# Bias additions of the attention projection and the expert output moved from GpSimd arithmetic to accumulating DMAs

A Trainium2 kernel in raw Bass, reviewed for correctness before it was run.

## The reference

~~~python
import numpy as np
import jax
import jax.numpy as jnp
def _softmax(x, axis=-1):
    return jax.nn.softmax(x, axis=axis)
def _gelu(x):
    return jax.nn.gelu(x, approximate=True)
def _silu(x):
    return jax.nn.silu(x)
def _sigmoid(x):
    return jax.nn.sigmoid(x)
def _layernorm(x, axis=-1, eps=1e-05):
    m = jnp.mean(x, axis=axis, keepdims=True)
    v = jnp.var(x, axis=axis, keepdims=True)
    return (x - m) / jnp.sqrt(v + eps)
def _scatter_add(tgt, idx, src, axis=0):
    return tgt.at[idx].add(src)
def _segment_sum(src, seg, n):
    return jax.ops.segment_sum(src, seg, n)
kernel_name = 'mk_decoder_postln_d1_seqx_r2_14f615'
def setup_inputs(seed: int=0):
    np.random.seed(seed)
    _w = jnp.asarray
    def _rec_inputs():
        import jax
        import jax.numpy as jnp
        _rk = jax.random.key(seed)
        x = -0.000125 + 0.9999 * jax.random.normal(jax.random.fold_in(_rk, 1), (16, 512, 512), jnp.float32)
        _lenS = 512 - jax.random.randint(jax.random.fold_in(_rk, 7), (16,), 0, max(1, 512 // 4) + 1, jnp.int32)
        _lenS2 = 512 - jax.random.randint(jax.random.fold_in(_rk, 8), (16,), 0, max(1, 512 // 4) + 1, jnp.int32)
        _ctx_1024P = jax.random.normal(jax.random.fold_in(_rk, 11), (16, 16, 512), jnp.float32)
        _ctx_1024c = jax.random.dirichlet(jax.random.fold_in(_rk, 511), 0.3 * jnp.ones((16,), jnp.float32), (16, 512))
        _ctx_1024t = jnp.einsum('bsk,bkd->bsd', _ctx_1024c, _ctx_1024P)
        _ctx_1024t = _ctx_1024t * jax.lax.rsqrt(jnp.mean(jnp.square(_ctx_1024t)) + 1e-12) * 0.953939
        ctx_1024 = -1.52775e-05 + 0.999936 * (_ctx_1024t + 0.3 * jax.random.normal(jax.random.fold_in(_rk, 611), (16, 512, 512), jnp.float32))
        return (x, ctx_1024)
    x, ctx_1024 = _rec_inputs()
    def _L0_attn_setup():
        import jax, jax.numpy as jnp
        import numpy as np
        N_EMBD = 512
        N_HEAD = 16
        HEAD_SIZE = N_EMBD // N_HEAD
        B, T = (8, 2048)
        EPS = 0.001
        key = jax.random.key(seed)
        k1, k2, k3 = jax.random.split(key, 3)
        x = jax.random.normal(k1, (B, T, N_EMBD), dtype=jnp.float32)
        Wqkv = jax.random.normal(k2, (3 * N_EMBD, N_EMBD), dtype=jnp.float32) * 0.02
        bqkv = jnp.zeros((3 * N_EMBD,), dtype=jnp.float32)
        Wproj = jax.random.normal(k3, (N_EMBD, N_EMBD), dtype=jnp.float32) * 0.02
        bproj = jnp.zeros((N_EMBD,), dtype=jnp.float32)
        scale = jnp.asarray(1.0 / np.sqrt(HEAD_SIZE), dtype=jnp.float32)
        return {'x': x, 'Wqkv': Wqkv, 'bqkv': bqkv, 'Wproj': Wproj, 'bproj': bproj, 'scale': scale}
    _L0_attn_all = _L0_attn_setup()
    _L0_attn_in = {k: v for k, v in _L0_attn_all.items() if k in ('Wqkv', 'bqkv', 'Wproj', 'bproj', 'scale')}
    del _L0_attn_all
    def _L0_xattn_setup():
        import jax, jax.numpy as jnp
        import numpy as np
        N_HEADS = 4
        IN_FEATURES = 512
        def _channel_attention(qm, km, vm, scale):
            b, n, c = qm.shape
            d = c // N_HEADS
            qh = qm.reshape(b, n, N_HEADS, d).transpose(0, 2, 3, 1)
            kh = km.reshape(b, n, N_HEADS, d).transpose(0, 2, 3, 1)
            vh = vm.reshape(b, n, N_HEADS, d).transpose(0, 2, 3, 1)
            scores = jnp.einsum('bhdn,bhen->bhde', qh, kh) * scale
            attn = jax.nn.softmax(scores, axis=-1)
            out = jnp.einsum('bhde,bhen->bhdn', attn, vh)
            return out.transpose(0, 3, 1, 2).reshape(b, n, c)
        key = jax.random.key(seed)
        ks = jax.random.split(key, 20)
        B, HW, C = (2, 8192, 512)
        inp = {'q': jax.random.normal(ks[0], (B, HW, C), dtype=jnp.float32), 'k': jax.random.normal(ks[1], (B, HW, C), dtype=jnp.float32), 'v': jax.random.normal(ks[2], (B, HW, C), dtype=jnp.float32)}
        names = ['wqg', 'bqg', 'wkg', 'bkg', 'wvg', 'bvg', 'wql', 'bql', 'wkl', 'bkl', 'wvl', 'bvl', 'wp', 'bp']
        for i, n in enumerate(names):
            inp[n] = jax.random.normal(ks[3 + i], (C,), dtype=jnp.float32)
        return inp
    _L0_xattn_all = _L0_xattn_setup()
    _L0_xattn_in = {k: v for k, v in _L0_xattn_all.items() if k in ('wqg', 'bqg', 'wkg', 'bkg', 'wvg', 'bvg', 'wql', 'bql', 'wkl', 'bkl', 'wvl', 'bvl', 'wp', 'bp')}
    del _L0_xattn_all
    def _L0_ffn_setup():
        import jax, jax.numpy as jnp
        import numpy as np
        D_MODEL = 512
        D_FF = 2048
        NUM_EXPERTS = 8
        B, N = (16, 512)
        key = jax.random.key(seed)
        ks = jax.random.split(key, 7)
        s_in = 1.0 / np.sqrt(D_MODEL)
        s_ff = 1.0 / np.sqrt(D_FF)
        return {'x': jax.random.normal(ks[0], (B, N, D_MODEL), dtype=jnp.float32), 'Wr': jax.random.uniform(ks[1], (D_MODEL, NUM_EXPERTS), jnp.float32, -s_in, s_in), 'br': jax.random.uniform(ks[2], (NUM_EXPERTS,), jnp.float32, -s_in, s_in), 'W1': jax.random.uniform(ks[3], (NUM_EXPERTS, D_MODEL, D_FF), jnp.float32, -s_in, s_in), 'b1': jax.random.uniform(ks[4], (NUM_EXPERTS, D_FF), jnp.float32, -s_in, s_in), 'W2': jax.random.uniform(ks[5], (NUM_EXPERTS, D_FF, D_MODEL), jnp.float32, -s_ff, s_ff), 'b2': jax.random.uniform(ks[6], (NUM_EXPERTS, D_MODEL), jnp.float32, -s_ff, s_ff)}
    _L0_ffn_all = _L0_ffn_setup()
    _L0_ffn_in = {k: v for k, v in _L0_ffn_all.items() if k in ('Wr', 'br', 'W1', 'b1', 'W2', 'b2')}
    del _L0_ffn_all
    return {'x': x, 'ctx_1024': ctx_1024, 'L0_attn_Wqkv': _L0_attn_in['Wqkv'], 'L0_attn_bqkv': _L0_attn_in['bqkv'], 'L0_attn_Wproj': _L0_attn_in['Wproj'], 'L0_attn_bproj': _L0_attn_in['bproj'], 'L0_attn_scale': _L0_attn_in['scale'], 'L0_xattn_wqg': _L0_xattn_in['wqg'], 'L0_xattn_bqg': _L0_xattn_in['bqg'], 'L0_xattn_wkg': _L0_xattn_in['wkg'], 'L0_xattn_bkg': _L0_xattn_in['bkg'], 'L0_xattn_wvg': _L0_xattn_in['wvg'], 'L0_xattn_bvg': _L0_xattn_in['bvg'], 'L0_xattn_wql': _L0_xattn_in['wql'], 'L0_xattn_bql': _L0_xattn_in['bql'], 'L0_xattn_wkl': _L0_xattn_in['wkl'], 'L0_xattn_bkl': _L0_xattn_in['bkl'], 'L0_xattn_wvl': _L0_xattn_in['wvl'], 'L0_xattn_bvl': _L0_xattn_in['bvl'], 'L0_xattn_wp': _L0_xattn_in['wp'], 'L0_xattn_bp': _L0_xattn_in['bp'], 'L0_ffn_Wr': _L0_ffn_in['Wr'], 'L0_ffn_br': _L0_ffn_in['br'], 'L0_ffn_W1': _L0_ffn_in['W1'], 'L0_ffn_b1': _L0_ffn_in['b1'], 'L0_ffn_W2': _L0_ffn_in['W2'], 'L0_ffn_b2': _L0_ffn_in['b2']}
def reference(x, ctx_1024, L0_attn_Wqkv, L0_attn_bqkv, L0_attn_Wproj, L0_attn_bproj, L0_attn_scale, L0_xattn_wqg, L0_xattn_bqg, L0_xattn_wkg, L0_xattn_bkg, L0_xattn_wvg, L0_xattn_bvg, L0_xattn_wql, L0_xattn_bql, L0_xattn_wkl, L0_xattn_bkl, L0_xattn_wvl, L0_xattn_bvl, L0_xattn_wp, L0_xattn_bp, L0_ffn_Wr, L0_ffn_br, L0_ffn_W1, L0_ffn_b1, L0_ffn_W2, L0_ffn_b2):
    import jax
    import jax.numpy as jnp
    def _L0_attn_ref(x, Wqkv, bqkv, Wproj, bproj, scale):
        import jax, jax.numpy as jnp
        import numpy as np
        N_EMBD = 512
        N_HEAD = 16
        HEAD_SIZE = N_EMBD // N_HEAD
        B, T = (8, 2048)
        EPS = 0.001
        Bsz, Tlen, C = x.shape
        H, D = (N_HEAD, HEAD_SIZE)
        qkv = jnp.einsum('btc,ec->bte', x, Wqkv) + bqkv
        q, k, v = jnp.split(qkv, 3, axis=-1)
        q = q.reshape(Bsz, Tlen, H, D) * scale
        k = k.reshape(Bsz, Tlen, H, D) * scale
        v = v.reshape(Bsz, Tlen, H, D)
        q = jax.nn.elu(q) + 1.0
        k = jax.nn.elu(k) + 1.0
        kv = k * v
        k_cumsum = jnp.cumsum(k, axis=1)
        kv_cumsum = jnp.cumsum(kv, axis=1)
        denom = jnp.einsum('bthd,bthd->bth', q, k_cumsum)
        denom = jnp.clip(denom, EPS, None)[..., None]
        y = q * kv_cumsum / denom
        y = y.reshape(Bsz, Tlen, C)
        return jnp.einsum('btc,ec->bte', y, Wproj) + bproj
    def _L0_xattn_ref(q, k, v, wqg, bqg, wkg, bkg, wvg, bvg, wql, bql, wkl, bkl, wvl, bvl, wp, bp):
        import jax, jax.numpy as jnp
        import numpy as np
        N_HEADS = 4
        IN_FEATURES = 512
        def _channel_attention(qm, km, vm, scale):
            b, n, c = qm.shape
            d = c // N_HEADS
            qh = qm.reshape(b, n, N_HEADS, d).transpose(0, 2, 3, 1)
            kh = km.reshape(b, n, N_HEADS, d).transpose(0, 2, 3, 1)
            vh = vm.reshape(b, n, N_HEADS, d).transpose(0, 2, 3, 1)
            scores = jnp.einsum('bhdn,bhen->bhde', qh, kh) * scale
            attn = jax.nn.softmax(scores, axis=-1)
            out = jnp.einsum('bhde,bhen->bhdn', attn, vh)
            return out.transpose(0, 3, 1, 2).reshape(b, n, c)
        scale = IN_FEATURES ** (-0.5)
        att_global = _channel_attention(q * wqg + bqg, k * wkg + bkg, v * wvg + bvg, scale)
        att_local = _channel_attention(q * wql + bql, k * wkl + bkl, v * wvl + bvl, scale)
        att = att_global + att_local
        return 2.0 * att * wp + bp
    def _L0_ffn_ref(x, Wr, br, W1, b1, W2, b2):
        import jax, jax.numpy as jnp
        import numpy as np
        D_MODEL = 512
        D_FF = 2048
        NUM_EXPERTS = 8
        B, N = (16, 512)
        scores = jnp.einsum('bh,he->be', x.mean(axis=1), Wr) + br
        top1 = jnp.argmax(scores, axis=-1)
        w1 = W1[top1]
        c1 = b1[top1]
        w2 = W2[top1]
        c2 = b2[top1]
        h = jax.nn.relu(jnp.einsum('bnh,bhf->bnf', x, w1) + c1[:, None, :])
        out = jnp.einsum('bnf,bfh->bnh', h, w2) + c2[:, None, :]
        return out
    x = _layernorm(x + _L0_attn_ref(x, L0_attn_Wqkv, L0_attn_bqkv, L0_attn_Wproj, L0_attn_bproj, L0_attn_scale), axis=-1)
    x = _layernorm(x + _L0_xattn_ref(x, ctx_1024, ctx_1024, L0_xattn_wqg, L0_xattn_bqg, L0_xattn_wkg, L0_xattn_bkg, L0_xattn_wvg, L0_xattn_bvg, L0_xattn_wql, L0_xattn_bql, L0_xattn_wkl, L0_xattn_bkl, L0_xattn_wvl, L0_xattn_bvl, L0_xattn_wp, L0_xattn_bp), axis=-1)
    x = _layernorm(x + _L0_ffn_ref(x, L0_ffn_Wr, L0_ffn_br, L0_ffn_W1, L0_ffn_b1, L0_ffn_W2, L0_ffn_b2), axis=-1)
    return x
_drawn_inputs = setup_inputs
def setup_inputs(seed=0):
    import zlib
    import numpy as np
    out = dict(_drawn_inputs(seed))
    spreads = {'L0_attn_bqkv': (0.0, 0.8), 'L0_attn_bproj': (0.0, 0.1)}
    factors = {'L0_attn_Wqkv': 8.0, 'L0_attn_Wproj': 8.0, 'L0_ffn_b1': 5.453, 'L0_ffn_b2': 4.437}
    for name, (base, spread) in spreads.items():
        noise = np.random.default_rng([zlib.crc32(name.encode()), seed]).standard_normal(out[name].shape)
        drawn = base * np.exp(spread * noise) if base else spread * noise
        out[name] = jnp.asarray(drawn.astype(out[name].dtype))
    for name, factor in factors.items():
        out[name] = (out[name] * factor).astype(out[name].dtype)
    return out
~~~

## The kernel before

This version passed the check below.

Parts that the change does not touch are left out, as marked.

~~~python
import concourse.bass as bass
from concourse import mybir
from contextlib import ExitStack
F32 = mybir.dt.float32
F32R = mybir.dt.float32r
U32 = mybir.dt.uint32
ALU = mybir.AluOpType
ACT = mybir.ActivationFunctionType
AX = mybir.AxisListType
P = 128
NB = 16
T = 512
C = 512
CC = C // P
TT = T // P
HD = 32
NH = C // HD
XH = 4
DFF = 2048
FC = DFF // P
NE = 8
SEG = P // TT
SUM = 32
EPS_DEN = 0.001
EPS_LN = 1e-05
XSCALE = float(C) ** -0.5
HALVES = 2 * FC
JOBS = 3 * CC
NQ = 3
NR = 2
NW = 3
NX = 4
JOB_AT = [4 * cc + n for cc in range(CC) for n in range(3)]
# ... lines 34 to 40 left out
def build(nc, d, out):
    wq_dram = nc.dram_tensor("wq_scratch", [JOBS, P, 2 * CC * P], F32, kind="Internal").ap()
    with ExitStack() as ctx:
        def sb(name, shape, dt=F32):
            return ctx.enter_context(nc.sbuf_tensor(name, shape, dt))
        def sem(name):
            return ctx.enter_context(nc.semaphore(name))
        wq = sb("wq", [P, NQ, 2, CC, P], F32R)
        wp_hi, wp_lo = sb("wp_hi", [P, CC, C], F32R), sb("wp_lo", [P, CC, C], F32R)
        raw = sb("raw", [P, NR, 2 * C])
        we_hi, we_lo = sb("we_hi", [P, NW, 2 * C], F32R), sb("we_lo", [P, NW, 2 * C], F32R)
        raw_q = raw[:, :, :].rearrange("p r (s n) -> p (r s) n", s=2)
        xT_raw = sb("xT_raw", [P, CC, T])
        qk = xT_raw
        xT_hi, xT_lo = sb("xT_hi", [P, CC, T], F32R), sb("xT_lo", [P, CC, T], F32R)
        y_hi, y_lo = xT_hi, xT_lo
        x2T_hi, x2T_lo = sb("x2T_hi", [P, CC, T], F32R), sb("x2T_lo", [P, CC, T], F32R)
        h_hi, h_lo = sb("h_hi", [P, 2, T], F32R), sb("h_lo", [P, 2, T], F32R)
        hid = sb("hid", [P, 2, T])
        rden_all = sb("rden_all", [P, T], F32R)
        head_all = sb("head_all", [P, CC, P], F32R)
        X = [sb(f"x{n}", [P, TT, C]) for n in range(NX)]
        ctx_tok = sb("ctx_tok", [P, TT, C])
        y = ctx_tok
        ctx_T = sb("ctx_T", [P, CC, T])
        e_f, r_f = sb("e_f", [P, T]), sb("r_f", [P, T])
        k_sum, kv_sum, q = sb("k_sum", [P, T]), sb("kv_sum", [P, T]), sb("q", [P, T])
        rows = sb("rows", [P, 9, C])
        WKG, BKG, WKL, BKL, WVG, BVG, WVL, BVL, BPROJ = range(9)
        c_sb = sb("c_sb", [P, XH, P])
        diag = sb("diag", [P, XH, P])
        s_a, a_v = sb("s_a", [P, 2, XH, P]), sb("a_v", [P, 2, XH, P])
        aT = sb("aT", [P, XH, P])
        const_b = sb("const_b", [P, C])
        x_sum = sb("x_sum", [P, C])
        b2 = sb("b2", [P, 1, C])
        ident, ones = sb("ident", [P, P]), sb("ones", [P, P])
        head_sum = sb("head_sum", [P, CC, SEG])
        den, rden = sb("den", [P, P], F32R), sb("rden", [P, P])
        junk_v = sb("junk_v", [P, 2, P])
        cols = sb("cols", [P, 6, XH])
        WQG, BQG, WQL, BQL, WP, BP = range(6)
        b_qkv, sb_qkv = sb("b_qkv", [P, 3 * CC]), sb("sb_qkv", [P, 3 * CC])
        scale = sb("scale", [P, 1])
        wr, br = sb("wr", [P, CC, NE]), sb("br", [1, NE])
        low_rows = sb("low_rows", [P, 1])
        half, ln_eps, minus = (sb(n, [P, TT]) for n in ("half", "ln_eps", "minus"))
        nbq, wp2 = sb("nbq", [P, 2, XH]), sb("wp2", [P, XH])
        c_col = sb("c_col", [P, XH])
        s_x, s_q = sb("s_x", [P, XH]), sb("s_q", [P, 2, XH])
        neg_max, neg_scaled, e_sum, e_rec, e_rec2, k_const = (
            sb(n, [P, 2, XH]) for n in ("neg_max", "neg_scaled", "e_sum", "e_rec", "e_rec2", "k_const"))
        k_all, k_all2 = sb("k_all", [P, XH]), sb("k_all2", [P, XH])
        m_col = sb("m_col", [P, CC])
        logits, top, found = sb("logits", [1, NE]), sb("top", [1, NE]), sb("found", [1, NE], U32)
        idx = sb("idx", [1, NB], U32)
        b1 = sb("b1", [P, 2, FC])
        stats, mv = sb("stats", [P, 3, TT, 6]), sb("mv", [P, 3, TT, 2])
        var_e, rstd, m_r, shift = (sb(n, [P, 3, TT]) for n in ("var_e", "rstd", "m_r", "shift"))
        M0, M1, M2, H_PS = (ctx.enter_context(nc.psum_tensor(n, [P, 512], F32)) for n in ("m0", "m1", "m2", "h_ps"))
        acc = [ctx.enter_context(nc.psum_tensor(f"acc{t}", [P, C], F32)) for t in range(TT)]
        AB = [M0, M1]
        den_ps = M0[:, 0:P]
        by_head = M2[:, :].rearrange("p (h e) -> p h e", h=XH)
        col_ps = M2[:, 0:XH * SUM].rearrange("p (h e) -> p h e", h=XH)
        route_ps = M2[0:1, 0:NE]
        TR_BANK = [M2, M0, M1, M2]
        made, masks_done, preset = sem("made"), sem("masks_done"), sem("preset")
        small_in, consts_in = sem("small_in"), sem("consts_in")
        rq_in = [sem(f"rq_in{s}") for s in range(4)]
        wp_in, wphi_done, wplo_done = sem("wp_in"), sem("wphi_done"), sem("wplo_done")
# ... lines 112 to 117 left out
        ek_done, eq_done = sem("ek_done"), sem("eq_done")
        k_done, kv_done, kc_done = sem("k_done"), sem("kv_done"), sem("kc_done")
        kvc_done, q_done, qk_done, num_done = sem("kvc_done"), sem("q_done"), sem("qk_done"), sem("num_done")
        den_mm, den_max, rden_done, rall_done, rb_mm = (sem(n) for n in ("den_mm", "den_max", "rden_done", "rall_done", "rb_mm"))
        y_done, yhi_done, ylo_done = sem("y_done"), sem("yhi_done"), sem("ylo_done")
        proj_mm, xb_done, res1_done = sem("proj_mm"), sem("xb_done"), sem("res1_done")
        st_done = [sem(f"st{n}_done") for n in range(3)]
        mv_done = [sem(f"mv{n}_done") for n in range(3)]
        ve_done = [sem(f"ve{n}_done") for n in range(3)]
        rstd_done = [sem(f"rstd{n}_done") for n in range(3)]
        mr_done = [sem(f"mr{n}_done") for n in range(3)]
        shift_done = [sem(f"shift{n}_done") for n in range(3)]
        x1_done, x2_done, norm_done = sem("x1_done"), sem("x2_done"), sem("norm_done")
        g_mm, sx_mm, c_mm, cb_done = sem("g_mm"), sem("sx_mm"), sem("c_mm"), sem("cb_done")
        csum_done, diag_done, sx_done, sq_done = sem("csum_done"), sem("diag_done"), sem("sx_done"), sem("sq_done")
        sc_done, max_done, nmax_done, exp_done = sem("sc_done"), sem("max_done"), sem("nmax_done"), sem("exp_done")
        rec_done, rec2_done, av_done = sem("rec_done"), sem("rec2_done"), sem("av_done")
        asum_done, kall_done, kall2_done, diag2_done = (sem(n) for n in ("asum_done", "kall_done", "kall2_done", "diag2_done"))
        aT_mm, kb_mm, aT_done, kb_done, x1c_done = (sem(n) for n in ("aT_mm", "kb_mm", "aT_done", "kb_done", "x1c_done"))
        out_mm, res2_done = sem("out_mm"), sem("res2_done")
        xsum_done, x2sum_done = sem("xsum_done"), sem("x2sum_done")
        mean_mm, mcol_done, route_mm, logit_done, top_done, found_done, idx_done = (
            sem(n) for n in ("mean_mm", "mcol_done", "route_mm", "logit_done", "top_done", "found_done", "idx_done"))
        tr_mm, x2hi_done, x2lo_done = sem("tr_mm"), sem("x2hi_done"), sem("x2lo_done")
        we_in = [sem(f"we_in{s}") for s in range(NR)]
        b1_in, b2_in = [sem("b1_in0"), sem("b1_in1")], sem("b2_in")
        whi_done, wlo_done = sem("whi_done"), sem("wlo_done")
        up_mm, h_done, hhi_done, hlo_done, down_mm, acc_mm = (
            sem(n) for n in ("up_mm", "h_done", "hhi_done", "hlo_done", "down_mm", "acc_mm"))
        b2_done, res3_done, stored = sem("b2_done"), sem("res3_done"), sem("stored")
        JOB_MM = (k_mm, v_mm, q_mm)
        block = ctx.enter_context(nc.Block())
        MADE = 12 + 5 * TT
        head_mask = s_a[:, 0, :, :]
        zeros = s_a[:, 1, :, :].rearrange("p h e -> p (h e)")
        @block.sync
        def _(sp):
            def load_raw(j):
                if j >= 4:
                    sp.wait_ge(wqlo_done, j - 3)
                sp.dma_start(raw_q[:, j % 4, :], d["w_qkv"][j]).then_inc(rq_in[j % 4], 16)
            def store_job(j):
                sp.wait_ge(wqhi_done, j + 1)
                sp.wait_ge(wqlo_done, j + 1)
                sp.dma_start(wq_dram[j], wq[:, j % NQ, :, :, :].rearrange("p s t n -> p (s t n)").bitcast(F32)).then_inc(wq_st[j % NQ], 16)
            def load_job(a, j):
                if (due := upto(a, CC, j // 3) if j >= NQ else upto(a - 1, CC, CC)) is not None:
                    sp.wait_ge(JOB_MM[j % NQ], due)
                if a == 1:
                    sp.wait_ge(wq_st[j % NQ], 16 * CC)
                sp.dma_start(wq[:, j % NQ, :, :, :].rearrange("p s t n -> p (s t n)").bitcast(F32), wq_dram[j]).then_inc(wq_in[j % NQ], 16)
            sp.dma_start(xT_raw[:, :, :], d["xT"][0]).then_inc(xT_in, 16)
            for j in range(3):
                load_raw(j)
            sp.dma_start(cols[:, :, :], d["cols"]).then_inc(small_in, 16)
            sp.dma_start(b_qkv[:, :], d["b_qkv"]).then_inc(small_in, 16)
            sp.dma_start(scale[:, :], d["scale"].broadcast_to([P, 1])).then_inc(small_in, 16)
            load_raw(3)
            sp.dma_start(rows[:, :, :], d["rows"].broadcast_to([P, 9, C])).then_inc(consts_in, 16)
            sp.dma_start(wr[:, :, :], d["wr"]).then_inc(consts_in, 16)
            sp.dma_start(br[:, :], d["br"]).then_inc(consts_in, 16)
            sp.dma_start(X[NX - 1][:, :, :].rearrange("p t n -> p (t n)"), d["w_proj"]).then_inc(wp_in, 16)
            for i in range(NB + 4):
                a, c, e, b, z = stages(i)
                for h in range(HALVES):
                    if h in JOB_AT:
                        j = JOB_AT.index(h)
                        if i == 0:
                            store_job(j)
                            if j + 4 < JOBS:
                                load_raw(j + 4)
                        if i > 0 and inside(a) and j + NQ < JOBS:
                            load_job(a, j + NQ)
                        if inside(a + 1) and j + NQ >= JOBS:
                            load_job(a + 1, j + NQ - JOBS)
                    if h == 11 and inside(z):
                        sp.wait_ge(norm_done, TT * z + TT)
                        sp.dma_start(out[z], X[z % NX][:, :, :]).then_inc(stored, 16)
                    if h == 15 and inside(a):
                        if (due := upto(z, 16, 16)) is not None:
                            sp.wait_ge(stored, due)
                        if a == NX - 1:
                            sp.wait_ge(wplo_done, 1)
                        sp.dma_start(X[a % NX][:, :, :], d["x_tok"][a]).then_inc(xtok_in, 16)
                    if h == 18 and inside(a + 1):
                        sp.wait_ge(den_mm, a + 1)
                        sp.dma_start(xT_raw[:, :, :], d["xT"][a + 1]).then_inc(xT_in, 16)
                    if h == 23 and inside(a):
                        sp.wait_ge(yhi_done, CC * a + CC)
                        sp.wait_ge(ylo_done, CC * a + CC)
                        sp.dma_start(ctx_tok[:, :, :], d["ctx_tok"][a]).then_inc(ctx_in, 16)
                    if h == 26 and inside(a):
                        if (due := upto(c, TT, TT)) is not None:
                            sp.wait_ge(out_mm, due)
                        if (due := upto(c, XH, XH)) is not None:
                            sp.wait_ge(csum_done, due)
                        sp.dma_start(ctx_T[:, :, :], d["ctxT"][a]).then_inc(ctxT_in, 16)
                    if h == 26 and inside(e):
                        sp.wait_ge(idx_done, e + 1)
                        expert = sp.value_load(idx[0:1, e:e + 1], min_val=0, max_val=NE - 1)
                        if (due := upto(e - 2, FC, FC)) is not None:
                            sp.wait_ge(h_done, due)
                        sp.dma_start(b1[:, e % 2, :], d["b1"][bass.ds(expert, 1)].rearrange("a p f -> p (a f)")).then_inc(b1_in[e % 2], 16)
                        if (due := upto(e - 1, 1, 1)) is not None:
                            sp.wait_ge(b2_done, due)
                        sp.dma_start(b2[:, 0, :], d["b2"][bass.ds(expert, 1), :].broadcast_to([P, C])).then_inc(b2_in, 16)
                    g = FC * b + h // 2 + 3
                    if h % 2 == 1 and 0 <= g < NB * FC:
                        if g >= NR:
                            sp.wait_ge(wlo_done, g - NR + 1)
                        sp.dma_start(raw[:, g % NR, :],
                                     d["w12"][bass.ds(expert, 1), g % FC].rearrange("a p n -> p (a n)")).then_inc(we_in[g % NR], 16)
            sp.wait_ge(stored, 16 * NB)
        @block.gpsimd
        def _(pool):
            for m, value in ((ident, 0.0), (ones, 1.0), (half, -0.5), (ln_eps, EPS_LN), (minus, -1.0), (low_rows, 0.0)):
                pool.memset(m[:, :], value).then_inc(made, 1)
            pool.memset(head_sum[:, :, :], 1.0).then_inc(made, 1)
            pool.memset(head_mask, 1.0).then_inc(made, 1)
            pool.memset(zeros, 0.0).then_inc(made, 1)
            twice = head_sum[:, :, :].rearrange("p t (r h) -> p t r h", r=2)
            masks = [(ident[:, :], ALU.not_equal, 1.0, 0, [[-1, P]], 1),
                     (twice, ALU.is_ge, 0.0, 0, [[P, CC], [0, 2], [-HD, NH]], 1),
                     (twice, ALU.is_ge, 0.0, HD - 1, [[-P, CC], [0, 2], [HD, NH]], -1)]
            for s in range(TT):
                rows_s = slice(s * SEG, s * SEG + SEG)
                part = head_mask[rows_s]
                masks += [(part, ALU.is_ge, 0.0, -C + HD - 1, [[-P, CC], [-1, P]], HD),
                          (part, ALU.is_ge, 1.0, -1, [[-P, CC], [-1, P]], HD),
                          (part, ALU.is_ge, 0.0, HD - 1, [[-P, CC], [-1, P]], HD),
                          (part, ALU.is_ge, 0.0, C, [[P, CC], [1, P]], -HD),
# ... lines 249 to 253 left out
            pool.wait_ge(made, MADE)
            pool.wait_ge(consts_in, 16 * 3)
            def rstd_of(n, b):
                pool.wait_ge(mv_done[n], TT * b + TT)
                if (due := upto(b - 1, TT, TT)) is not None:
                    pool.wait_ge((x1_done, x2_done, norm_done)[n], due)
                pool.tensor_tensor(var_e[:, n, :], mv[:, n, :, 1], ln_eps[:, :], ALU.add).then_inc(ve_done[n], 1)
                pool.wait_ge(ve_done[n], b + 1)
                pool.tensor_tensor(rstd[:, n, :], var_e[:, n, :], half[:, :], ALU.pow).then_inc(rstd_done[n], 1)
                pool.wait_ge(rstd_done[n], b + 1)
                pool.tensor_tensor(m_r[:, n, :], mv[:, n, :, 0], rstd[:, n, :], ALU.mult).then_inc(mr_done[n], 1)
                pool.wait_ge(mr_done[n], b + 1)
                pool.tensor_tensor(shift[:, n, :], m_r[:, n, :], minus[:, :], ALU.mult).then_inc(shift_done[n], 1)
            def tile_sum(b, done):
                x = X[b % NX]
                pool.tensor_tensor(x_sum[:, :], x[:, 0, :], x[:, 1, :], ALU.add).then_inc(done, 1)
                for t in range(2, TT):
                    pool.wait_ge(done, (TT - 1) * b + t - 1)
                    pool.tensor_tensor(x_sum[:, :], x_sum[:, :], x[:, t, :], ALU.add).then_inc(done, 1)
            def diagonal(col, done):
                pool.tensor_tensor(diag[:, :, :], ident[:, :].unsqueeze(1).broadcast_to([P, XH, P]),
                                   col[:, :].unsqueeze(2).broadcast_to([P, XH, P]), ALU.mult).then_inc(done, 1)
            for i in range(NB + 4):
                a, c, e, b, z = stages(i)
                if inside(b):
                    pool.wait_ge(tr_mm, CC * b + CC)
                    pool.wait_ge(b2_in, 16 * b + 16)
                    pool.tensor_tensor(X[b % NX][:, :, :], X[b % NX][:, :, :],
                                       b2[:, 0:1, :].broadcast_to([P, TT, C]), ALU.add).then_inc(b2_done, 1)
                if inside(c):
                    pool.wait_ge(csum_done, XH * c + XH)
                    if (due := upto(c - 1, 1, 1)) is not None:
                        pool.wait_ge(kb_mm, due)
                    diagonal(c_col, diag_done)
                if inside(e):
                    pool.wait_ge(x2_done, TT * e + TT)
                    if (due := upto(c, 1, 1)) is not None:
                        pool.wait_ge(sx_mm, due)
                    tile_sum(e, x2sum_done)
                if inside(z):
                    rstd_of(2, z)
                if inside(a):
                    pool.wait_ge(xtok_in, 16 * a + 16)
                    pool.tensor_tensor(X[a % NX][:, :, :], X[a % NX][:, :, :],
                                       rows[:, BPROJ:BPROJ + 1, :].broadcast_to([P, TT, C]), ALU.add).then_inc(xb_done, 1)
                if inside(c):
                    pool.wait_ge(kall2_done, c + 1)
                    pool.wait_ge(c_mm, c + 1)
                    diagonal(k_all2, diag2_done)
                    pool.wait_ge(kb_done, c + 1)
                    pool.wait_ge(g_mm, c + 1)
                    pool.wait_ge(xsum_done, (TT - 1) * c + TT - 1)
                    for t in range(TT):
                        pool.tensor_tensor(X[c % NX][:, t, :], X[c % NX][:, t, :], const_b[:, :], ALU.add).then_inc(x1c_done, 1)
                    rstd_of(1, c)
                if inside(a):
                    rstd_of(0, a)
                    pool.wait_ge(x1_done, TT * a + TT)
                    if (due := upto(e, 1, 1)) is not None:
                        pool.wait_ge(mean_mm, due)
                    if (due := upto(c, 1, 1)) is not None:
                        pool.wait_ge(sx_mm, due)
                    tile_sum(a, xsum_done)
        @block.scalar
        def _(act):
            def split_job(j):
                act.wait_ge(rq_in[j % 4], 16 * (j // 4) + 16)
                if j >= NQ:
                    act.wait_ge(JOB_MM[j % NQ], j // NQ)
                    act.wait_ge(wq_st[j % NQ], 16 * (j // NQ))
# ... lines 324 to 341 left out
            def normalise(n, b):
                act.wait_ge(shift_done[n], b + 1)
                x = X[b % NX]
                for t in range(TT):
                    act.activation(x[:, t, :], x[:, t, :], ACT.Identity, bias=shift[:, n, t:t + 1],
# ... lines 347 to 367 left out
            def hidden(b, f):
                n = FC * b + f
                act.wait_ge(up_mm, n + 1)
                if f == 0:
                    act.wait_ge(b1_in[b % 2], 16 * (b // 2) + 16)
                if n >= 2:
                    act.wait_ge(hlo_done, n - 1)
# ... lines 375 to 379 left out
            def mix(i, h):
# ... lines 381 to 425 left out
                if h == 16 and i == 0:
                    act.wait_ge(wp_in, 16)
                    act.activation(wp_hi[:, :, :].rearrange("p t n -> p (t n)"),
                                   X[NX - 1][:, :, :].rearrange("p t n -> p (t n)"), ACT.Copy).then_inc(wphi_done, 1)
                    act.wait_ge(made, MADE)
                    act.activation(head_all[:, :, :], head_mask, ACT.Copy).then_inc(masks_done, 1)
# ... lines 432 to 476 left out
        def _(dve):
# ... lines 478 to 488 left out
            def keys(a, cc):
                dve.wait_ge(ek_done, 2 * CC * a + 2 * cc + 2)
                if (due := upto(a, CC, cc)) is not None:
                    dve.wait_ge(qk_done, due)
                dve.scalar_tensor_tensor(k_sum[:, :], e_f[:, :], 1.0, r_f[:, :], ALU.min, ALU.add).then_inc(k_done, 1)
            def values(a, cc):
                dve.wait_ge(v_mm, CC * a + cc + 1)
# ... lines 496 to 498 left out
                dve.scalar_tensor_tensor(kv_sum[:, :], AB[(3 * cc + 1) % 2][:, :], b_qkv[:, 2 * CC + cc:2 * CC + cc + 1],
                                         k_sum[:, :], ALU.add, ALU.mult).then_inc(kv_done, 1)
                dve.wait_ge(kv_done, CC * a + cc + 1)
                dve.tensor_tensor_scan(k_sum[:, :], k_sum[:, :], k_sum[:, :], 0.0, ALU.add, ALU.bypass).then_inc(kc_done, 1)
                dve.tensor_tensor_scan(kv_sum[:, :], kv_sum[:, :], kv_sum[:, :], 0.0, ALU.add, ALU.bypass).then_inc(kvc_done, 1)
            def queries(a, cc):
                dve.wait_ge(eq_done, 2 * CC * a + 2 * cc + 2)
                if (due := upto(a, CC, cc)) is not None:
                    dve.wait_ge(num_done, due)
                dve.scalar_tensor_tensor(q[:, :], e_f[:, :], 1.0, r_f[:, :], ALU.min, ALU.add).then_inc(q_done, 1)
                dve.wait_ge(q_done, CC * a + cc + 1)
                dve.wait_ge(kc_done, CC * a + cc + 1)
# ... lines 511 to 518 left out
            def denominator(a):
# ... lines 520 to 527 left out
                dve.wait_ge(rden_done, 3 * a + 2)
                dve.scalar_tensor_tensor(rden[:, :], den[:, :].bitcast(F32), low_rows[:, 0:1], rden[:, :],
                                         ALU.mult, ALU.add).then_inc(rden_done, 1)
            def times_reciprocal(a, cc):
                dve.wait_ge(rb_mm, CC * a + cc + 1)
                dve.wait_ge(num_done, CC * a + cc + 1)
                dve.tensor_tensor(y[:, cc, :], y[:, cc, :], AB[(cc + 1) % 2][:, :], ALU.mult).then_inc(y_done, 1)
            def low_part(a, cc):
                dve.wait_ge(yhi_done, CC * a + cc + 1)
                dve.tensor_tensor(y_lo[:, cc, :], y[:, cc, :], y_hi[:, cc, :].bitcast(F32), ALU.subtract).then_inc(ylo_done, 1)
            def statistics(n, b, t):
                done = (res1_done, res2_done, res3_done)[n]
                dve.wait_ge(done, TT * b + t + 1)
                if (due := upto(b - 1, TT, TT)) is not None:
                    dve.wait_ge(mv_done[n], due)
                dve.bn_stats(stats[:, n, t, :], X[b % NX][:, t, :]).then_inc(st_done[n], 1)
            def moments(n, b):
                for t in range(TT):
                    dve.wait_ge(st_done[n], TT * b + t + 1)
                    if t == 0:
                        if (due := upto(b - 1, 1, 1)) is not None:
                            dve.wait_ge(shift_done[n], due)
                    dve.bn_aggr(mv[:, n, t, :], stats[:, n, t, :]).then_inc(mv_done[n], 1)
            def residual1(a, t):
                dve.wait_ge(proj_mm, TT * a + t + 1)
                dve.wait_ge(xb_done, a + 1)
                x = X[a % NX][:, t, :]
                dve.tensor_tensor(x, AB[(t + 1) % 2][:, :], x, ALU.add).then_inc(res1_done, 1)
            def residual2(c, t):
                dve.wait_ge(out_mm, TT * c + t + 1)
                dve.wait_ge(x1c_done, TT * c + t + 1)
                x = X[c % NX][:, t, :]
                dve.tensor_tensor(x, M2[:, :], x, ALU.add).then_inc(res2_done, 1)
            def residual3(z, t):
                if t < TT - 1:
                    dve.wait_ge(acc_mm, (TT - 1) * z + t + 1)
                else:
                    dve.wait_ge(down_mm, FC * z + FC)
                dve.wait_ge(b2_done, z + 1)
                x = X[z % NX][:, t, :]
                dve.tensor_tensor(x, acc[t][:, :], x, ALU.add).then_inc(res3_done, 1)
            def row(n):
                return rows[:, n, :].rearrange("p (h e) -> p h e", h=XH)
            def per_channel(col):
                return col.unsqueeze(2).broadcast_to([P, XH, P])
            def scores_inner(c):
                dve.wait_ge(g_mm, c + 1)
                if (due := upto(c - 1, 4 * XH, 4 * XH)) is not None:
                    dve.wait_ge(av_done, due)
                for v, wqv in enumerate((WQG, WQL)):
                    dve.tensor_tensor(s_a[:, v, :, :], by_head, per_channel(cols[:, wqv, :]), ALU.mult).then_inc(sc_done, 1)
            def scores_ctx(c):
                dve.wait_ge(cb_done, c + 1)
                for v, bq in enumerate((BQG, BQL)):
                    dve.tensor_tensor(a_v[:, v, :, :], c_sb[:, :, :], per_channel(cols[:, bq, :]), ALU.mult).then_inc(sc_done, 1)
                dve.wait_ge(sc_done, 12 * c + 4)
                for v in range(2):
                    dve.tensor_tensor(s_a[:, v, :, :], s_a[:, v, :, :], a_v[:, v, :, :], ALU.add).then_inc(sc_done, 1)
                for v, wk in enumerate((WKG, WKL)):
                    dve.wait_ge(sc_done, 12 * c + 5 + v)
                    dve.tensor_tensor(s_a[:, v, :, :], s_a[:, v, :, :], row(wk), ALU.mult).then_inc(sc_done, 1)
            def token_sums(c):
                dve.wait_ge(sx_done, c + 1)
                dve.tensor_tensor(s_q[:, 0, :], s_x[:, :], cols[:, WQG, :], ALU.mult).then_inc(sq_done, 1)
                dve.tensor_tensor(s_q[:, 1, :], s_x[:, :], cols[:, WQL, :], ALU.mult).then_inc(sq_done, 1)
                dve.wait_ge(sq_done, 3 * c + 2)
                dve.tensor_tensor(s_q[:, :, :], s_q[:, :, :], nbq[:, :, :], ALU.add).then_inc(sq_done, 1)
            def scores_bias(c):
                dve.wait_ge(sq_done, 3 * c + 3)
                dve.wait_ge(sc_done, 12 * c + 6)
                for v, bk in enumerate((BKG, BKL)):
                    dve.tensor_tensor(a_v[:, v, :, :], row(bk), per_channel(s_q[:, v, :]), ALU.mult).then_inc(sc_done, 1)
            def scores_max(c):
                for v in range(2):
                    dve.wait_ge(sc_done, 12 * c + 9 + v)
                    dve.tensor_tensor(s_a[:, v, :, :], s_a[:, v, :, :], a_v[:, v, :, :], ALU.add).then_inc(sc_done, 1)
                for v in range(2):
                    dve.wait_ge(sc_done, 12 * c + 11 + v)
# ... lines 606 to 609 left out
            def weigh(c, v):
# ... lines 611 to 615 left out
                if (due := upto(c - 1, 1, 1)) is not None:
                    dve.wait_ge(kall_done, due)
                wv, bv = ((WVG, BVG), (WVL, BVL))[v]
                for h in range(XH):
                    if (due := upto(c, 4 * XH, 2 * XH * v + max(h - 1, 0))) is not None:
                        dve.wait_ge(av_done, due)
                    dve.scalar_tensor_tensor(junk_v[:, h % 2, :], s_a[:, v, h, :], e_rec2[:, v, h:h + 1],
                                             rows[:, bv, h * P:h * P + P],
                                             ALU.mult, ALU.mult, accum_out=k_const[:, v, h:h + 1]).then_inc(av_done, 1)
                for h in range(XH):
                    dve.scalar_tensor_tensor(a_v[:, v, h, :], s_a[:, v, h, :], e_rec2[:, v, h:h + 1],
                                             rows[:, wv, h * P:h * P + P], ALU.mult, ALU.mult).then_inc(av_done, 1)
                    if v == 1 and h == 0:
                        dve.wait_ge(av_done, 4 * XH * c + 3 * XH)
                        dve.tensor_tensor(k_all[:, :], k_const[:, 0, :], k_const[:, 1, :], ALU.add).then_inc(kall_done, 1)
                    if v == 1 and h == 1:
                        dve.wait_ge(kall_done, c + 1)
                        if (due := upto(c - 1, 1, 1)) is not None:
                            dve.wait_ge(diag2_done, due)
                        dve.tensor_tensor(k_all2[:, :], k_all[:, :], cols[:, BP, :], ALU.add).then_inc(kall2_done, 1)
                if v == 1:
                    dve.wait_ge(av_done, 4 * XH * c + 4 * XH)
                    dve.tensor_tensor(a_v[:, 0, :, :], a_v[:, 0, :, :], a_v[:, 1, :, :], ALU.add).then_inc(asum_done, 1)
            def choose(e):
                dve.wait_ge(route_mm, e + 1)
                dve.tensor_tensor(logits[:, :], route_ps, br[:, :], ALU.add).then_inc(logit_done, 1)
                dve.wait_ge(logit_done, e + 1)
                dve.max(top[:, :], logits[:, :]).then_inc(top_done, 1)
                dve.wait_ge(top_done, e + 1)
                dve.max_index(found[:, :], top[:, :], logits[:, :]).then_inc(found_done, 1)
                dve.wait_ge(found_done, e + 1)
                dve.tensor_copy(idx[0:1, e:e + 1], found[:, 0:1]).then_inc(idx_done, 1)
            def split_x2(b, j):
                dve.wait_ge(x2hi_done, CC * b + j + 1)
# ... lines 650 to 663 left out
            def mix(i, h):
# ... lines 665 to 667 left out
                if h == 2 and i == 1:
                    dve.wait_ge(consts_in, 16 * 3)
                    dve.wait_ge(masks_done, 2)
                if i == 0 and h in JOB_AT:
# ... lines 672 to 702 left out
                if h == 16 and i == 0:
                    dve.wait_ge(wphi_done, 1)
                    dve.tensor_tensor(wp_lo[:, :, :], X[NX - 1][:, :, :], wp_hi[:, :, :].bitcast(F32), ALU.subtract).then_inc(wplo_done, 1)
                if h == 16 and inside(c):
                    weigh(c, 0)
# ... lines 708 to 754 left out
        def _(pe):
# ... lines 756 to 815 left out
            def gram(c):
# ... lines 817 to 822 left out
                for h in range(XH):
                    hs = slice(h * P, h * P + P)
                    for t in range(TT):
                        last = pe.matmul(by_head[:, h, :], X[c % NX][:, t, hs], ctx_tok[:, t, hs], start=(t == 0), stop=(t == TT - 1))
                last.then_inc(g_mm, 1)
            def ctx_sums(c):
# ... lines 829 to 873 left out
            def transpose_x2(b, j):
# ... lines 875 to 884 left out
                for t in range(TT):
                    last = pe.transpose(TR_BANK[j][:, t * P:t * P + P], X[b % NX][:, t, j * P:j * P + P], ident[:, :])
                last.then_inc(tr_mm, 1)
            def up(b, f):
# ... lines 889 to 912 left out
            def mix(i, h):
# ... lines 914 to 929 left out
                if h == 17 and inside(a):
                    if a == 0:
                        pe.wait_ge(made, MADE)
                        pe.wait_ge(consts_in, 16 * 3)
                        pe.wait_ge(masks_done, 2)
                    denominator(a)
# ... lines 936 to 959 left out
def kernel(**inputs):
    import numpy as np
    import concourse.bacc as bacc
    from concourse.bass_utils import run_bass_kernel_spmd
    g = {k: np.asarray(v) for k, v in inputs.items()}
    def tokens(x):
        return x.reshape(NB, TT, P, C).transpose(0, 2, 1, 3)
    def channels(x):
        return x.transpose(0, 2, 1).reshape(NB, CC, P, T).transpose(0, 2, 1, 3)
    def column(v):
        return v.reshape(-1, P).T
    def weights(w):
        return w.T.reshape(CC, P, -1).transpose(1, 0, 2)
    x_names = {n: g[f"L0_xattn_{n}"] for n in
               ("wqg", "bqg", "wkg", "bkg", "wvg", "bvg", "wql", "bql", "wkl", "bkl", "wvl", "bvl", "wp", "bp")}
    wq, wk, wv = np.split(g["L0_attn_Wqkv"], 3, axis=0)
    w1 = g["L0_ffn_W1"].reshape(NE, CC, P, FC, P).transpose(0, 3, 2, 1, 4).reshape(NE, FC, P, C)
    w2 = g["L0_ffn_W2"].reshape(NE, FC, P, C)
    laid = {
        "xT": channels(g["x"]),
        "x_tok": tokens(g["x"]),
        "ctx_tok": tokens(g["ctx_1024"]),
        "ctxT": channels(g["ctx_1024"]),
        "w_qkv": np.stack([weights(w).reshape(P, CC, CC, P).transpose(2, 0, 1, 3).reshape(CC, P, CC * P)
                           for w in (wk, wv, wq)], axis=1).reshape(JOBS, P, CC * P),
        "w_proj": weights(g["L0_attn_Wproj"]).reshape(P, CC * C),
        "b_qkv": column(g["L0_attn_bqkv"]),
        "scale": g["L0_attn_scale"].reshape(1, 1),
        "rows": np.stack([x_names[n] for n in ("wkg", "bkg", "wkl", "bkl", "wvg", "bvg", "wvl", "bvl")]
                         + [g["L0_attn_bproj"]])[None],
        "cols": np.stack([column(x_names[n]) for n in ("wqg", "bqg", "wql", "bql", "wp", "bp")], axis=1),
        "wr": g["L0_ffn_Wr"].reshape(CC, P, NE).transpose(1, 0, 2),
        "br": g["L0_ffn_br"].reshape(1, NE),
        "w12": np.concatenate([w1, w2], axis=3),
        "b1": g["L0_ffn_b1"].reshape(NE, FC, P).transpose(0, 2, 1),
        "b2": g["L0_ffn_b2"],
    }
    nc = bacc.Bacc("TRN2", target_bir_lowering=False, num_devices=1, dynamic_dma_scratch_size=2048)
    arrays, d = {}, {}
    for name, a in laid.items():
        a = np.ascontiguousarray(a)
        arrays[f"in_{name}"] = a
        d[name] = nc.dram_tensor(f"in_{name}", a.shape, mybir.dt.from_np(a.dtype), kind="ExternalInput").ap()
    out = nc.dram_tensor("out_dram", (NB, P, TT, C), F32, kind="ExternalOutput").ap()
    build(nc, d, out)
    r = run_bass_kernel_spmd(nc, [arrays], core_ids=[0])
    got = r.results[0]["out_dram"]
    return got.transpose(0, 2, 1, 3).reshape(NB, T, C)
~~~

## The change

The kernel adds `bproj` to the token tile before the first residual and the chosen expert's `b2` before the third. This version drops the two GpSimd `tensor_tensor` additions and issues accumulating DMAs from the GpSimd queue, which add the broadcast DRAM row straight into `X`. That removes the `b2` staging buffer, its load, its semaphore and the ninth entry of `rows`, and it frees GpSimd time. The consumers now wait on `xb_done` and `b2_done` in steps of 16.

~~~diff
--- before.py
+++ after.py
@@ -64,17 +64,16 @@
         y = ctx_tok
         ctx_T = sb("ctx_T", [P, CC, T])
         e_f, r_f = sb("e_f", [P, T]), sb("r_f", [P, T])
         k_sum, kv_sum, q = sb("k_sum", [P, T]), sb("kv_sum", [P, T]), sb("q", [P, T])
-        rows = sb("rows", [P, 9, C])
-        WKG, BKG, WKL, BKL, WVG, BVG, WVL, BVL, BPROJ = range(9)
+        rows = sb("rows", [P, 8, C])
+        WKG, BKG, WKL, BKL, WVG, BVG, WVL, BVL = range(8)
         c_sb = sb("c_sb", [P, XH, P])
         diag = sb("diag", [P, XH, P])
         s_a, a_v = sb("s_a", [P, 2, XH, P]), sb("a_v", [P, 2, XH, P])
         aT = sb("aT", [P, XH, P])
         const_b = sb("const_b", [P, C])
         x_sum = sb("x_sum", [P, C])
-        b2 = sb("b2", [P, 1, C])
         ident, ones = sb("ident", [P, P]), sb("ones", [P, P])
         head_sum = sb("head_sum", [P, CC, SEG])
         den, rden = sb("den", [P, P], F32R), sb("rden", [P, P])
         junk_v = sb("junk_v", [P, 2, P])
@@ -139,9 +138,9 @@
         mean_mm, mcol_done, route_mm, logit_done, top_done, found_done, idx_done = (
             sem(n) for n in ("mean_mm", "mcol_done", "route_mm", "logit_done", "top_done", "found_done", "idx_done"))
         tr_mm, x2hi_done, x2lo_done = sem("tr_mm"), sem("x2hi_done"), sem("x2lo_done")
         we_in = [sem(f"we_in{s}") for s in range(NR)]
-        b1_in, b2_in = [sem("b1_in0"), sem("b1_in1")], sem("b2_in")
+        b1_in = [sem("b1_in0"), sem("b1_in1")]
         whi_done, wlo_done = sem("whi_done"), sem("wlo_done")
         up_mm, h_done, hhi_done, hlo_done, down_mm, acc_mm = (
             sem(n) for n in ("up_mm", "h_done", "hhi_done", "hlo_done", "down_mm", "acc_mm"))
         b2_done, res3_done, stored = sem("b2_done"), sem("res3_done"), sem("stored")
@@ -172,9 +171,9 @@
             sp.dma_start(cols[:, :, :], d["cols"]).then_inc(small_in, 16)
             sp.dma_start(b_qkv[:, :], d["b_qkv"]).then_inc(small_in, 16)
             sp.dma_start(scale[:, :], d["scale"].broadcast_to([P, 1])).then_inc(small_in, 16)
             load_raw(3)
-            sp.dma_start(rows[:, :, :], d["rows"].broadcast_to([P, 9, C])).then_inc(consts_in, 16)
+            sp.dma_start(rows[:, :, :], d["rows"].broadcast_to([P, 8, C])).then_inc(consts_in, 16)
             sp.dma_start(wr[:, :, :], d["wr"]).then_inc(consts_in, 16)
             sp.dma_start(br[:, :], d["br"]).then_inc(consts_in, 16)
             sp.dma_start(X[NX - 1][:, :, :].rearrange("p t n -> p (t n)"), d["w_proj"]).then_inc(wp_in, 16)
             for i in range(NB + 4):
@@ -217,11 +216,8 @@
                         expert = sp.value_load(idx[0:1, e:e + 1], min_val=0, max_val=NE - 1)
                         if (due := upto(e - 2, FC, FC)) is not None:
                             sp.wait_ge(h_done, due)
                         sp.dma_start(b1[:, e % 2, :], d["b1"][bass.ds(expert, 1)].rearrange("a p f -> p (a f)")).then_inc(b1_in[e % 2], 16)
-                        if (due := upto(e - 1, 1, 1)) is not None:
-                            sp.wait_ge(b2_done, due)
-                        sp.dma_start(b2[:, 0, :], d["b2"][bass.ds(expert, 1), :].broadcast_to([P, C])).then_inc(b2_in, 16)
                     g = FC * b + h // 2 + 3
                     if h % 2 == 1 and 0 <= g < NB * FC:
                         if g >= NR:
                             sp.wait_ge(wlo_done, g - NR + 1)
@@ -275,12 +271,13 @@
                                    col[:, :].unsqueeze(2).broadcast_to([P, XH, P]), ALU.mult).then_inc(done, 1)
             for i in range(NB + 4):
                 a, c, e, b, z = stages(i)
                 if inside(b):
+                    pool.wait_ge(idx_done, b + 1)
+                    expert = pool.value_load(idx[0:1, b:b + 1], min_val=0, max_val=NE - 1)
                     pool.wait_ge(tr_mm, CC * b + CC)
-                    pool.wait_ge(b2_in, 16 * b + 16)
-                    pool.tensor_tensor(X[b % NX][:, :, :], X[b % NX][:, :, :],
-                                       b2[:, 0:1, :].broadcast_to([P, TT, C]), ALU.add).then_inc(b2_done, 1)
+                    pool.dma_start(X[b % NX][:, :, :], d["b2"][bass.ds(expert, 1), :].unsqueeze(1).broadcast_to([P, TT, C]),
+                                   accum_op=ALU.add).then_inc(b2_done, 16)
                 if inside(c):
                     pool.wait_ge(csum_done, XH * c + XH)
                     if (due := upto(c - 1, 1, 1)) is not None:
                         pool.wait_ge(kb_mm, due)
@@ -293,10 +290,9 @@
                 if inside(z):
                     rstd_of(2, z)
                 if inside(a):
                     pool.wait_ge(xtok_in, 16 * a + 16)
-                    pool.tensor_tensor(X[a % NX][:, :, :], X[a % NX][:, :, :],
-                                       rows[:, BPROJ:BPROJ + 1, :].broadcast_to([P, TT, C]), ALU.add).then_inc(xb_done, 1)
+                    pool.dma_start(X[a % NX][:, :, :], d["b_proj"].broadcast_to([P, TT, C]), accum_op=ALU.add).then_inc(xb_done, 16)
                 if inside(c):
                     pool.wait_ge(kall2_done, c + 1)
                     pool.wait_ge(c_mm, c + 1)
                     diagonal(k_all2, diag2_done)
@@ -549,9 +545,9 @@
                             dve.wait_ge(shift_done[n], due)
                     dve.bn_aggr(mv[:, n, t, :], stats[:, n, t, :]).then_inc(mv_done[n], 1)
             def residual1(a, t):
                 dve.wait_ge(proj_mm, TT * a + t + 1)
-                dve.wait_ge(xb_done, a + 1)
+                dve.wait_ge(xb_done, 16 * a + 16)
                 x = X[a % NX][:, t, :]
                 dve.tensor_tensor(x, AB[(t + 1) % 2][:, :], x, ALU.add).then_inc(res1_done, 1)
             def residual2(c, t):
                 dve.wait_ge(out_mm, TT * c + t + 1)
@@ -562,9 +558,9 @@
                 if t < TT - 1:
                     dve.wait_ge(acc_mm, (TT - 1) * z + t + 1)
                 else:
                     dve.wait_ge(down_mm, FC * z + FC)
-                dve.wait_ge(b2_done, z + 1)
+                dve.wait_ge(b2_done, 16 * z + 16)
                 x = X[z % NX][:, t, :]
                 dve.tensor_tensor(x, acc[t][:, :], x, ALU.add).then_inc(res3_done, 1)
             def row(n):
                 return rows[:, n, :].rearrange("p (h e) -> p h e", h=XH)
@@ -984,10 +980,10 @@
                            for w in (wk, wv, wq)], axis=1).reshape(JOBS, P, CC * P),
         "w_proj": weights(g["L0_attn_Wproj"]).reshape(P, CC * C),
         "b_qkv": column(g["L0_attn_bqkv"]),
         "scale": g["L0_attn_scale"].reshape(1, 1),
-        "rows": np.stack([x_names[n] for n in ("wkg", "bkg", "wkl", "bkl", "wvg", "bvg", "wvl", "bvl")]
-                         + [g["L0_attn_bproj"]])[None],
+        "rows": np.stack([x_names[n] for n in ("wkg", "bkg", "wkl", "bkl", "wvg", "bvg", "wvl", "bvl")])[None],
+        "b_proj": g["L0_attn_bproj"].reshape(1, 1, C),
         "cols": np.stack([column(x_names[n]) for n in ("wqg", "bqg", "wql", "bql", "wp", "bp")], axis=1),
         "wr": g["L0_ffn_Wr"].reshape(CC, P, NE).transpose(1, 0, 2),
         "br": g["L0_ffn_br"].reshape(1, NE),
         "w12": np.concatenate([w1, w2], axis=3),
~~~

## The check

The check is the build for the chip, then a run in the instruction-level simulator with its race detector on. The run must end, and the outputs must be finite and agree with the reference within bounds. The ways it can end:

A. it passes
B. a data race: two accesses to the same memory (SBUF, PSUM or DRAM) that nothing orders, a PSUM bank conflict among them
C. a semaphore race: a wait that different increments can meet, or an increment or clear that is not ordered with a wait and can change what the wait sees
D. deadlock or hang: instructions wait on each other for ever, whether the build finds the cycle, the simulator stops, or the run times out
E. NaN or inf turns up in an output or on the way
F. wrong values: finite, but they differ from the reference by more than the check allows
G. a read of memory that was never written or still holds another tile's data, or an access out of bounds
H. the build refuses the kernel: no space, an operand or instruction that the hardware rules do not allow, or a check of the builder such as low-precision accumulation
I. the chip stops the program with an error

## The review, before the run

Several function bodies are left out. Stages are inferred from `NB + 4` trips, `X[n % NX]` and the weight prefetch index: a = i, c = i-1, e = i-2, b = i-3, z = i-4.

**Accumulate into X[a], `xb_done`.** The DMA follows `pool.wait_ge(xtok_in, 16 * a + 16)`, so the token load has landed. `residual1` waits `16 * a + 16`. Before the next trip the pool runs `rstd_of(0, a)`, which waits `mv_done[0]`. That follows `bn_stats`, `res1_done` and so the wait on `xb_done`. DMA a is therefore complete before DMA a+1 is issued, and only one is ever in flight. Safe.

**Accumulate into X[b], the data.** Earlier accesses are the PE transposes, closed by `pool.wait_ge(tr_mm, CC * b + CC)`, and the pool's own `tile_sum` in the previous trip. A DMA is asynchronous, so pool program order is not the argument for the latter. The new `idx_done` wait closes it, since the index comes from the router, which needs the sum signalled by `x2sum_done`. The reader `residual3` waits `16 * z + 16`. The data order holds only if that count identifies DMA z.

**`b2_done`, the counts.** The old increments were +1 from in-order pool instructions. They are now DMA completions on one semaphore.
- Trip i = 3 issues DMA 0 (b = 0).
- Trip i = 4 issues DMA 1 (b = 1) as the pool's first work of the trip, after `idx_done >= 2` and `tr_mm >= 8`.
- In the same trip DVE runs `residual3(0, t)`, which waits `b2_done >= 16`.

The pool's code has no `wait_ge` on `b2_done`. `rstd_of(2, z)` with z = 0, which implies DMA 0 finished, stands after DMA 1 has been issued. The one other waiter, SP's `sp.wait_ge(b2_done, due)`, was removed along with the `b2` load.

If nothing else orders DMA 1 behind DMA 0, 16 can come from DMA 0, from DMA 1, or from a mixture such as 8 + 8. The Trainium skill, in "DMA: Bandwidth & Descriptors", says that two DMAs in flight on one semaphore make such a wait pass early, and that sharing a queue does not order completions. The same would then hold for every z from 0 to 14.

**Could `tr_mm` supply the order?** It would if transposing batch 1 followed `residual3(0, 0)`. The transposes need X, free banks among M0, M1 and M2, and for j = 3 the evacuation of M2 by `split_x2(1, 0)`. They do not touch `acc`. Order could come from DVE running `residual3(0, 0)` before `split_x2(1, 0)`. The transposes must be split before the first `up(b, 0)`, while `residual3` waits for the previous batch's last `down`. The pool's own order, `tr_mm` first and `rstd_of(2, z)` fourth, points the same way. That part of `mix` is hidden, so this is likely but not proved.

The rest of the kernel gives overlapping transfers into rotating slots a semaphore per slot (`rq_in[j % 4]`, `we_in[g % NR]`, `b1_in[e % 2]`). `b2_done` does not.

**Other checks.**
- `consts_in` still gets three DMAs and waits for 48. `rows` is 8 wide on both sides.
- No deadlock: the old pool wait on `b2_in` already implied `idx_done`.
- `idx` is read by `value_load` after `idx_done >= b + 1`.
- Shapes: `[1, C]` unsqueezed and broadcast to `[P, TT, C]` matches X. The source may repeat; the destination names each element once.
- Accumulating in a DMA is allowed from GpSimd, and both sides are fp32.
- Descriptors: 512 rows of 2 KiB over 16 engines is 32 per engine plus completion. At 16 bytes each that is 528 bytes against `dynamic_dma_scratch_size=2048`; doubling it for the destination read still fits. A stricter builder check is a small risk.
- Numerics: the same fp32 additions in the same order.

**Least trust:** the `b2_done` wait in `residual3` against the accumulate issued at the top of the pool's next trip.

A 0.28, B 0.07, C 0.54, D 0.02, E 0.01, F 0.02, G 0.01, H 0.04, I 0.01

Forecast: C

## The result

The version failed with a semaphore race.

~~~text
SemaphoreRace: DVE (I-14176) waits for semaphore $220 b2_done >= 224, which can be met by Pool (I-3595) (incremented it to 224) and also by Pool (I-3649) (incremented it to 240): on hardware the wait may pass after either.
~~~

## The repair

A later version passed the same check. Against the failing version:

~~~diff
--- before.py
+++ after.py
@@ -137,19 +137,19 @@
         xsum_done, x2sum_done = sem("xsum_done"), sem("x2sum_done")
         mean_mm, mcol_done, route_mm, logit_done, top_done, found_done, idx_done = (
             sem(n) for n in ("mean_mm", "mcol_done", "route_mm", "logit_done", "top_done", "found_done", "idx_done"))
         tr_mm, x2hi_done, x2lo_done = sem("tr_mm"), sem("x2hi_done"), sem("x2lo_done")
         we_in = [sem(f"we_in{s}") for s in range(NR)]
         b1_in = [sem("b1_in0"), sem("b1_in1")]
         whi_done, wlo_done = sem("whi_done"), sem("wlo_done")
         up_mm, h_done, hhi_done, hlo_done, down_mm, acc_mm = (
             sem(n) for n in ("up_mm", "h_done", "hhi_done", "hlo_done", "down_mm", "acc_mm"))
-        b2_done, res3_done, stored = sem("b2_done"), sem("res3_done"), sem("stored")
+        b2_done, res3_done, stored = [sem("b2_done0"), sem("b2_done1")], sem("res3_done"), sem("stored")
         JOB_MM = (k_mm, v_mm, q_mm)
         block = ctx.enter_context(nc.Block())
         MADE = 12 + 5 * TT
         head_mask = s_a[:, 0, :, :]
         zeros = s_a[:, 1, :, :].rearrange("p h e -> p (h e)")
         @block.sync
         def _(sp):
             def load_raw(j):
                 if j >= 4:
@@ -270,19 +270,19 @@
                 pool.tensor_tensor(diag[:, :, :], ident[:, :].unsqueeze(1).broadcast_to([P, XH, P]),
                                    col[:, :].unsqueeze(2).broadcast_to([P, XH, P]), ALU.mult).then_inc(done, 1)
             for i in range(NB + 4):
                 a, c, e, b, z = stages(i)
                 if inside(b):
                     pool.wait_ge(idx_done, b + 1)
                     expert = pool.value_load(idx[0:1, b:b + 1], min_val=0, max_val=NE - 1)
                     pool.wait_ge(tr_mm, CC * b + CC)
                     pool.dma_start(X[b % NX][:, :, :], d["b2"][bass.ds(expert, 1), :].unsqueeze(1).broadcast_to([P, TT, C]),
-                                   accum_op=ALU.add).then_inc(b2_done, 16)
+                                   accum_op=ALU.add).then_inc(b2_done[b % 2], 16)
                 if inside(c):
                     pool.wait_ge(csum_done, XH * c + XH)
                     if (due := upto(c - 1, 1, 1)) is not None:
                         pool.wait_ge(kb_mm, due)
                     diagonal(c_col, diag_done)
                 if inside(e):
                     pool.wait_ge(x2_done, TT * e + TT)
                     if (due := upto(c, 1, 1)) is not None:
                         pool.wait_ge(sx_mm, due)
@@ -553,19 +553,19 @@
                 dve.wait_ge(out_mm, TT * c + t + 1)
                 dve.wait_ge(x1c_done, TT * c + t + 1)
                 x = X[c % NX][:, t, :]
                 dve.tensor_tensor(x, M2[:, :], x, ALU.add).then_inc(res2_done, 1)
             def residual3(z, t):
                 if t < TT - 1:
                     dve.wait_ge(acc_mm, (TT - 1) * z + t + 1)
                 else:
                     dve.wait_ge(down_mm, FC * z + FC)
-                dve.wait_ge(b2_done, 16 * z + 16)
+                dve.wait_ge(b2_done[z % 2], 16 * (z // 2) + 16)
                 x = X[z % NX][:, t, :]
                 dve.tensor_tensor(x, acc[t][:, :], x, ALU.add).then_inc(res3_done, 1)
             def row(n):
                 return rows[:, n, :].rearrange("p (h e) -> p h e", h=XH)
             def per_channel(col):
                 return col.unsqueeze(2).broadcast_to([P, XH, P])
             def scores_inner(c):
                 dve.wait_ge(g_mm, c + 1)
                 if (due := upto(c - 1, 4 * XH, 4 * XH)) is not None:
~~~

## Why

**The fault.** The change turns the `b2` addition from a GpSimd `tensor_tensor` that adds 1 to `b2_done` into a DMA on the GpSimd queue that adds 16:

`pool.dma_start(X[b % NX][:, :, :], ... accum_op=ALU.add).then_inc(b2_done, 16)`

Every batch uses the same semaphore, and `residual3` waits on a running total:

`dve.wait_ge(b2_done, 16 * z + 16)`

That total identifies DMA z only if DMA z+1 cannot add to the semaphore until DMA z has added its whole 16. A `tensor_tensor` runs in the engine's own stream. A DMA is only issued there and finishes later.

**The message, counted out.** 224 = 16 * 13 + 16, so the refused wait belongs to `residual3(13, t)`. Numbering from 0, DMA 13 raises the semaphore to 224 and DMA 14 raises it to 240. The two Pool instructions named are thus the accumulates for batches 13 and 14, and nothing orders the second after the wait.

**Why nothing orders them.** In the block that issues DMA b the pool waits on two things:
- `pool.wait_ge(idx_done, b + 1)`, which concerns routing of the same batch.
- `pool.wait_ge(tr_mm, CC * b + CC)`, which concerns its transposes.

Neither follows from `residual3` of the batch before; the report shows that for 13 and 14. The pool's code has no `wait_ge` on `b2_done`. For z = 13 an indirect link is `rstd_of(2, z)`: its `mv_done[2]` wait needs `bn_aggr`, hence `bn_stats`, `res3_done` and the `b2_done` wait. Within a trip, `if inside(z)` comes after `if inside(b)`. With b one ahead of z, the mapping inferred in the review and matched by the 224/240 pair, DMA z+1 is issued before that link.

The change also removed SP's wait on `b2_done` before the `b2` load, and with it the pool's wait on `b2_in`. Read by their arguments, those two held each addition until the previous one was done. Keeping that chain with the DMA is not run.

**The repair.** It has three changed lines, and all belong to the fault:
- `[sem("b2_done0"), sem("b2_done1")]` makes one semaphore per parity.
- `.then_inc(b2_done[b % 2], 16)` alternates them.
- `dve.wait_ge(b2_done[z % 2], 16 * (z // 2) + 16)` counts within one parity.

For z = 13 the wait is now `b2_done[1] >= 112`, met by the seventh DMA of odd batches. DMA 14 adds to the other semaphore. The next to add to this one is DMA 15, issued one trip after DMA 14. In DMA 14's trip the pool has by then passed `rstd_of(2, 13)`, and so all four `residual3(13, t)` waits. The same argument covers each pair z and z+2.

This is a cure. A wait can now be met only by the transfer it names, and two DMAs may still overlap. The repaired version passed.

**The other new DMA.** `xb_done` stays a single semaphore and passed unchanged. `rstd_of(0, a)` runs in the same trip, so DMA a is consumed before DMA a+1 is issued.

**Not settled.** The message names one wait. It does not say which t it is, why batch 13 is named, or whether every earlier batch races too. The bodies of `stages`, `mix` and `split_x2` are left out.

## On a chip

It could do harm: the Trainium skill, "DMA: Bandwidth & Descriptors", says that completions of two DMAs in flight on one semaphore can together fill the count, so `residual3` could read `X` before part of the bias had landed, and reports such stale reads on trn2 in one test program. In this kernel the needed delay is long, because an SDMA engine would have to lag on DMA z while another had already finished its share of DMA z+1; no chip run is shown, so how often it would happen is unknown.

## The review in hindsight

The review forecast C and named the mechanism and the wait. The deciding step was to ask what in the pool's own stream implies that DMA z has finished, to find `rstd_of(2, z)`, and to notice that it "stands after DMA 1 has been issued". Noting that SP's `b2_done` wait had been removed closed another route, and comparing with `we_in[g % NR]` and `b1_in[e % 2]` pointed to the form the repair took.

It left 0.28 on a pass because the order between the transposes of one batch and `residual3` of the previous one runs through `mix`, which is left out. That doubt was fair. Its worked case was batches 0 and 1, extended to "every z from 0 to 14"; the run confirms the pair 13 and 14 only.

Clearing `xb_done` by the chain through `mv_done[0]` was also right: the repaired version keeps that line and passes.

## What to carry to other kernels

When an engine instruction that signals a semaphore is replaced by a DMA, changing the step from 1 to 16 may not be enough: program order on the issuing engine no longer orders the completions. For each running-total wait, find the line that keeps the next DMA on that semaphore from being issued before the wait has passed or the DMAs it counts have added their whole increments. If there is none, give each transfer in flight its own semaphore, and check that reuse of a slot is ordered. When a staging buffer is removed, check which order its waits were supplying.
